# A change to a kernel

A Trainium2 kernel in raw Bass. Each change is traced through the code before it is run; then its result is given, and at the end why.

## The inputs

From the reference program:

~~~python
kernel_name = 'mk_conv_seq_d1_conv_nhwc192_r2_188ace'
~~~

The reference program's inputs, by name, type and shape:

~~~text
x: float32 [8, 64, 64, 96]
L0_conv_u_w: float32 [288, 96]
L0_conv_u_b: float32 [288]
L0_conv_v_w: float32 [288, 96]
L0_conv_v_b: float32 [288]
L0_conv_o_w: float32 [96, 288]
L0_conv_o_b: float32 [96]
L0_conv_rpe1_pos_w: float32 [256, 1]
L0_conv_rpe1_pos_b: float32 [256]
L0_conv_rpe1_lw: float32 [3, 256, 256]
L0_conv_rpe1_lb: float32 [3, 256]
L0_conv_rpe1_out_w: float32 [288, 256]
L0_conv_rpe1_out_b: float32 [288]
L0_conv_rpe2_pos_w: float32 [256, 1]
L0_conv_rpe2_pos_b: float32 [256]
L0_conv_rpe2_lw: float32 [3, 256, 256]
L0_conv_rpe2_lb: float32 [3, 256]
L0_conv_rpe2_out_w: float32 [288, 256]
L0_conv_rpe2_out_b: float32 [288]
~~~

## The kernel

This version passes the check below. Parts that the changes do not touch are left out, as marked.

~~~python
import itertools
import concourse.bass as bass
from concourse import mybir
from contextlib import ExitStack
IMAGES, HEIGHT, WIDTH, E = 8, 64, 64, 96
D = 288
RPE, LAYERS = 256, 3
EPS = 1e-8
P = 128
H = P // 2
NB = 4
STEPS = HEIGHT // 2
HALVES = IMAGES // NB
ALL_STEPS = HALVES * STEPS
KE = E + 1
NCH = 3
KW = (P, P, D - 2 * P)
REST = 3 * KW[2]
UNIT = 8
UNITS = D // UNIT
RC = RPE // P
TOK = NB * P
CH = 4
CHUNKS = STEPS // CH
PAIRS = 4
STAGES = 3
EARLY = 256
ROOT_GUESS = 0x1FBD1DF5
def tno_kernel(nc, x, x_eT, u_wT, u_b, v_wT, v_b, o_wT, o_b, pos_w, pos_b, lwT, lb, out_wT, out_b, out):
    f32, f32r, i32 = mybir.dt.float32, mybir.dt.float32r, mybir.dt.int32
    ALU, ACT, AX = mybir.AluOpType, mybir.ActivationFunctionType, mybir.AxisListType
    ctx = ExitStack()
    with ctx:
        base = -(-nc.sbuf_base // 32) * 32
        def place(name, shape, offset, dtype=f32):
            return nc.alloc_sbuf_tensor_at(name, shape, dtype, offset=base + offset)
        V_BYTES = STEPS * D * NB * 4
        v = place("v", [P, D // 2, STEPS * NB, 2], 0)
        free_rows = place("free_rows", [P, D // 2, 2, P], 0)
        def rows(first, count, width=P, partitions=slice(0, P)):
            return free_rows[partitions, first:first + count, 1, 0:width]
        CHUNK_ROWS = CH * NB
        FREE_CHUNKS = CHUNKS // 2
        LW = FREE_CHUNKS * CHUNK_ROWS
        OW = LW + 2 * LAYERS * RC * RC
        OB = OW + 2 * RC * NCH
        RH = OB + 2 * NCH
        RSQ, RIN, W_RAW = RH + 2 * RC, RH + 4 * RC, RH + 6 * RC
        X_FREE = W_RAW + 2 * NCH
        assert X_FREE + CHUNK_ROWS <= D // 2
        def lw_row(n, o, layer, c):
            return LW + ((n * RC + o) * LAYERS + layer) * RC + c
        def by_network(first):
            return rows(first, 2 * RC).rearrange("p (n c) k -> p n c k", n=2)
        r_h, r_sq, r_in = by_network(RH), by_network(RSQ), by_network(RIN)
        V = V_BYTES
        U_BYTES = D * NB * 4
# ... lines 58 to 60 left out
        XHL = [22528, 32768]
        xh = [place(f"xh{k}", [KE, TOK], V + XHL[k], f32r) for k in range(2)]
        xl = [place(f"xl{k}", [KE, TOK], V + XHL[k] + 2048, f32r) for k in range(2)]
# ... lines 64 to 68 left out
        def x_chunk(c):
            if c < FREE_CHUNKS:
                return rows(CHUNK_ROWS * c, CHUNK_ROWS, E)
            if c == FREE_CHUNKS:
# ... lines 73 to 79 stand in the diff
        x_sq = place("x_sq", [P, CH * NB, E], V + 43008)
        r_a = place("r_a", [P, 2, D], V + 50688)
        r_diag = place("r_diag", [P, 2, P], V + 52992)
        r_pos = place("r_pos", [P, P], V + 54016)
        r_ones = place("r_ones", [P, P], V + 54528)
        r_posi = place("r_posi", [P, P], V + 55040, i32)
        wo_raw = place("wo_raw", [P, NCH, E], V + 20608)
        r_pw = place("r_pw", [P, 2, 2, RC], V + 20480)
        r_lb = place("r_lb", [P, 2, LAYERS, RC], V + 20512)
        K = V + 55552
        wv = place("wv", [KE, 2, D], K, f32r)
        wu = place("wu", [KE, 2, D], K + 2304, f32r)
        wo = place("wo", [P, 5, E], K + 4608, f32r)
        minus = place("minus", [P, 1], K + 6528)
        ident = place("ident", [P, P], K + 6560)
        swap = place("swap", [P, P], K + 7072)
        rn = place("rn", [P, ALL_STEPS * NB], K + 7584)
        n_tmp = place("n_tmp", [P, 3, CH * NB + 2], K + 8608)
        assert base + K + 8832 <= nc.sbuf_usable_end
        def u_tile(half, r):
            return u_out if half or r % 2 else u_in[:, 2]
        ps = ctx.enter_context(nc.psum_tensor("ps", [P, 8, 512], f32))
# ... lines 102 to 107 stand in the diff
            return ctx.enter_context(nc.semaphore(name))
        x_first_loaded, x_all_loaded = sem("x_first_loaded"), sem("x_all_loaded")
        weights_loaded, wo_loaded, wo_split = sem("weights_loaded"), sem("wo_loaded"), sem("wo_split")
        w_split, w_lows = sem("w_split"), sem("w_lows")
        pos_loaded, rpe_loaded = sem("pos_loaded"), sem("rpe_loaded")
        zeroed, consts_ready, positions = sem("zeroed"), sem("consts_ready"), sem("positions")
        dve_chain, norm_chain = sem("dve_chain"), sem("norm_chain")
        rpe_squared, rpe_summed, rpe_diag = sem("rpe_squared"), sem("rpe_summed"), sem("rpe_diag")
        rpe_spread, rpe_normed, rpe_layer = sem("rpe_spread"), sem("rpe_normed"), sem("rpe_layer")
        a_ready, a_stored = sem("a_ready"), sem("a_stored")
        xn_loaded, squared, norms_summed, norms_ready = (
            sem("xn_loaded"), sem("squared"), sem("norms_summed"), sem("norms_ready"))
        xa_loaded = [sem(f"xa_loaded{k}") for k in range(2)]
        x_scaled, x_transposed, xh_ready, xl_ready = (
            sem("x_scaled"), sem("x_transposed"), sem("xh_ready"), sem("xl_ready"))
        projected, silu_done = sem("projected"), sem("silu_done")
        rows_set, g_rows_set = sem("rows_set"), sem("g_rows_set")
        ua_stored = [sem(f"ua_stored{k}") for k in range(2)]
        ub_stored = sem("ub_stored")
        u_loaded = [sem(f"u_loaded{k}") for k in range(CH)]
        ug_part, ug_ready, y_transposed = sem("ug_part"), sem("ug_ready"), sem("y_transposed")
        gh_ready, gl_ready = sem("gh_ready"), sem("gl_ready")
        o_projected, o_ready = sem("o_projected"), sem("o_ready")
        xe_loaded = [[sem(f"xe_loaded{h}{k}") for k in range((2, CH)[h])] for h in range(2)]
        o_stored = [[sem(f"o_stored{h}{k}") for k in range((2, CH)[h])] for h in range(2)]
        stage_loaded = [sem(f"stage_loaded{k}") for k in range(STAGES)]
        toepA_ready, toepB_ready = sem("toepA_ready"), sem("toepB_ready")
# ... lines 135 to 141 stand in the diff
        def wait(engine, semaphore, count):
            if isinstance(count, int) and count <= 0:
                return
            engine.wait_ge(semaphore, count)
        def chunks(engine, body, alone=1, after=None, tail=2):
            for c in range(alone):
                body(c, c == 0, False)
            if after:
                after()
            with engine.Fori(alone, CHUNKS - tail) as c:
                body(c, False, False)
            for c in range(CHUNKS - tail, CHUNKS):
                body(c, False, c == CHUNKS - 1)
        Y_PARTS, TILES = 3, 4
        def conv_through(engine, half, unit):
            engine.wait_ge(conv_out, Y_PARTS * (UNITS * half + unit + 1))
        block = ctx.enter_context(nc.Block())
        @block.sync
        def _(sp):
            def rows_of(half, step, steps, i):
                j, first = step // (STEPS // 2), STEPS * half + 2 * (step % (STEPS // 2))
                return x[first:first + 2 * steps].rearrange("s (q c) (j i e) -> j i c (s q) e", q=2, j=2, i=2)[j, i]
            def tokens_of(array, half, step):
                j, first = step // (STEPS // 2), STEPS * half + 2 * (step % (STEPS // 2))
                return array[first:first + 2].rearrange("s e (j m) -> j e s m", j=2)[j]
            def load_x_all(c):
# ... lines 168 to 179 stand in the diff
                                 ).then_inc(weights_loaded, 16)
            load_x_all(1)
            sp.dma_start(r_lb[:], lb).then_inc(rpe_loaded, 16)
# ... lines 183 to 203 left out
            def load_norms(j):
                sp.wait_ge(norms_summed, 1 + CHUNKS + j)
                for i in range(2):
                    sp.dma_start(x_n[H * i:H * i + H], rows_of(1, CH * j, CH, i)).then_inc(xn_loaded, 16)
# ... lines 208 to 210 left out
            def load_u(half, t, r):
                sp.dma_start(u_in[:, r % CH].rearrange("p n c -> p (n c)"),
                             u_dram[half, bass.ds(t, 1)].rearrange("s p m -> p (s m)")).then_inc(u_loaded[r % CH], 16)
# ... lines 214 to 226 left out
            def load_stage(half, n):
                k = n % STAGES
                if n >= STAGES:
                    sp.wait_ge(toepA_ready, UNITS * half + n - STAGES + 1)
                    sp.wait_ge(toepB_ready, 2 * (UNITS * half + n - STAGES + 1))
# ... lines 232 to 238 stand in the diff
                    load_x_all(c + 3)
# ... lines 240 to 246 stand in the diff
                    if 0 <= part < A_PARTS:
                        store_a(part)
# ... lines 249 to 279 stand in the diff
            def phase_b0():
                sp.wait_ge(x_transposed, STEPS + 1)
# ... lines 282 to 329 left out
        def _(pool):
# ... lines 331 to 336 left out
            for k in range(2):
                nc.gpsimd.tensor_copy(swap[:, H * k:H * k + H], ident[:, H - H * k:P - H * k]).then_inc(consts_ready, 1)
            nc.gpsimd.iota(r_posi[:], pattern=[[-1, P]], base=WIDTH - 1, channel_multiplier=0).then_inc(positions, 1)
            pool.wait_ge(positions, 1)
            nc.gpsimd.tensor_copy(r_pos[:], r_posi[:]).then_inc(positions, 1)
            def scale(xs, source, r):
# ... lines 343 to 349 stand in the diff
                pool.wait_ge(norms_ready, CHUNKS + chunk + 2)
                pool.wait_ge(xa_loaded[r % 2], 32 * loads)
                scale(STEPS + t, xa[r % 2][:], r)
# ... lines 353 to 377 stand in the diff
            for c in range(CHUNKS):
                phase_a(c, c == 0, c == CHUNKS - 1)
            def zero(tile, count):
                for k in range(2):
                    nc.gpsimd.memset(tile[H * k:H * k + H, :, H - H * k:P - H * k], 0.0).then_inc(toep_zeroed, 1)
# ... lines 383 to 423 left out
        def _(act):
            def high_x(xs, r, bank=X_BANK):
                act.wait_ge(x_transposed, xs + 1)
                wait(act, projected, PAIRS * (xs - 1))
                nc.scalar.copy(xh[r % 2][0:E], ps[0:E, bank]).then_inc(xh_ready, 1)
# ... lines 429 to 444 stand in the diff
                if k < 2:
                    nc.scalar.copy(tile[:, 2 * k], ps[:, bank]).then_inc(gh_ready, 1)
                else:
                    w = KW[2]
                    nc.scalar.copy(tile[0:w, 4], ps[0:w, bank]).then_inc(gh_ready, 1)
                    nc.scalar.copy(tile[2 * w:3 * w, 4], ps[0:w, bank]).then_inc(gh_ready, 1)
            act.wait_ge(weights_loaded, 4 * 16)
            for n, w in enumerate((wv, wu)):
                nc.scalar.copy(w[:, 0].rearrange("p (h q) -> p h q", h=NCH), rows(W_RAW + NCH * n, NCH, E, slice(0, KE))
                               ).then_inc(w_split, 1)
            high_x(0, 0)
# ... lines 456 to 471 stand in the diff
                    act.wait_ge(vt_transposed, N + 1)
                    wait(act, conv_done, N - 1)
                    nc.scalar.copy(vt[n % 2][:], ps[:, VT_BANK:VT_BANK + 2].rearrange("p b (c m) -> p (b c) m", m=P)
                                   ).then_inc(vt_ready, 1)
                def evacuate_y(n):
                    act.wait_ge(conv_done, UNITS * half + n + 1)
# ... lines 478 to 484 stand in the diff
                                       ).then_inc(conv_out, 1)
                evacuate_vt(0)
                for n in range(UNITS):
# ... lines 488 to 524 left out
        def _(dve):
            links = [0]
            def link(instruction):
                links[0] += 1
                instruction.then_inc(dve_chain, 1)
                dve.wait_ge(dve_chain, links[0])
# ... lines 531 to 544 left out
            def norms(first_step, steps, batch, layer=None):
                cols = steps * NB
                wide = cols if layer is None else cols + 2
                total, root, inv = (n_tmp[:, k, 0:wide] for k in range(3))
                small = [lambda: nc.vector.tensor_scalar(total[:, 0:cols], total[:, 0:cols], 1.0 / E, None, ALU.mult)]
                small += inverse(total, root, inv)
                small += [lambda: nc.vector.reciprocal(rn[:, bass.ds(first_step * NB, cols)], root[:, 0:cols])]
                links = len(small) - 1
                def piece(k):
                    if k == 0:
# ... lines 555 to 561 stand in the diff
                    if k == links and layer is not None:
                        link(nc.vector.reciprocal(inv[:, cols:wide], root[:, cols:wide]))
                        for n in range(2):
                            nc.vector.tensor_scalar(r_diag[:, n], ident[:], inv[:, cols + n:cols + n + 1], None,
                                                    ALU.mult).then_inc(rpe_diag, 1)
                return [lambda k=k: piece(k) for k in range(len(small))]
            def sum_squares(steps, x2, batch, squares):
# ... lines 569 to 577 stand in the diff
                return norms(STEPS + CH * j, CH, 1 + CHUNKS + j)
            def run(pieces):
                for piece in pieces:
                    piece()
            def rpe_square():
                nc.vector.tensor_tensor(out=rows(RSQ, 2 * RC), in0=rows(RH, 2 * RC), in1=rows(RH, 2 * RC), op=ALU.mult
                                        ).then_inc(rpe_squared, 1)
            def rpe_norm(layer):
# ... lines 586 to 633 stand in the diff
                for c in range(RC):
# ... lines 635 to 660 stand in the diff
                nc.vector.tensor_copy(wo[:, 0:4:2], wo_raw[:, 0:2]).then_inc(wo_split, 1)
                nc.vector.tensor_copy(wo[0:REST + 2, 4], wo_raw[0:REST + 2, 2]).then_inc(wo_split, 1)
                nc.vector.tensor_scalar(minus[bias], ident[bias, REST + 1:REST + 2], -1.0, None, ALU.mult
# ... lines 664 to 669 left out
                nc.vector.scalar_tensor_tensor(out=wo[bias, 4], in0=wo[bias, 4].bitcast(f32), scalar=minus[bias],
                                               in1=wo_raw[bias, 2], op0=ALU.mult, op1=ALU.add).then_inc(wo_split, 1)
            split_wo()
            def phase_c(half):
                def toeplitz(axis, n):
                    N = UNITS * half + n
# ... lines 676 to 689 stand in the diff
                    add_x(0, STEPS - 1, STEPS - 1, 16 * (STEPS // 2))
                dve.wait_ge(projected, PAIRS * STEPS * (half + 1))
# ... lines 692 to 695 left out
                else:
                    dve.wait_ge(ua_stored[1], 16 * (STEPS // 2))
                toeplitz(1, 1)
                for n in range(UNITS):
# ... lines 700 to 718 stand in the diff
                dve.wait_ge(gh_ready, (NCH + 1) * m + (k + 1 if k < 2 else k + 2))
# ... lines 720 to 724 left out
            def add_x(half, t, r, loads):
# ... lines 726 to 729 left out
                bank = O_BANK if half == 0 else 6 + r % 2
# ... lines 731 to 758 left out
            chunks(dve, body1)
            for t in range(STEPS - 2, STEPS):
# ... lines 761 to 798 stand in the diff
                wait(pe, xl_ready, xs)
# ... lines 800 to 817 stand in the diff
                    last = nc.tensor.transpose(columns[:, n // 2, n % 2], u_in[:, r % CH, n, k * P:k * P + KW[k]], ident[:])
                last.then_inc(y_transposed, 1)
            def project_out(m, tile, bank, free, which=range(NCH)):
                for k in which:
# ... lines 822 to 824 left out
                    if k < NCH - 1:
                        for s, (gp, wp) in enumerate(SPLIT):
                            nc.tensor.matmul(ps[0:E, bank], wo[:, 2 * k + wp], tile[:, 2 * k + gp],
                                             start=(k + s == 0), stop=False)
# ... lines 829 to 860 stand in the diff
                    wait(pe, vt_ready, N)
                    for c in range(UNIT):
                        last = nc.tensor.transpose(ps[:, VT_BANK + c // NB, (c % NB) * P:(c % NB + 1) * P],
                                                   v[:, UNIT // 2 * n + c // 2, :, c % 2], (ident, swap)[c // NB][:])
                    last.then_inc(vt_transposed, 1)
                def along_columns(n):
# ... lines 867 to 870 left out
                    for c in range(NB):
                        for i, o, b in ((0, 0, 0), (1, 1, 0), (0, 1, 1), (1, 0, 1)):
                            of, to, ch = slice(H * i, H * i + H), slice(H * o, H * o + H), NB * b + c
# ... lines 874 to 900 left out
            def body0(c, first, last):
                for r in range(CH):
                    t = CH * c + r
                    xs = STEPS + t
                    start = first and r == 0
                    banks = [Y_BANK + (NCH * r + k) % 2 for k in range(NCH)]
                    if start:
# ... lines 908 to 914 stand in the diff
                        transpose_g(0, t, r, k, banks[k], 0 if start else NCH * t + (k - 1))
                    if not start:
# ... lines 917 to 940 stand in the diff
                        project_out(STEPS + t - 1, g1[(r + 1) % 2], 6 + (r + 1) % 2, 0 if first and r < 3 else STEPS + t - 2)
# ... lines 942 to 976 left out
~~~

## The check

Each version is built for the chip and then run in the instruction-level simulator with its race detector on. The run must end, and the outputs must be finite and agree with the reference within bounds. A version can fail by a data race, a semaphore race, a deadlock, NaN or inf, wrong values, a read of memory that it has not written, or a refusal by the build. The simulator fills memory that was never written with NaN and refuses most reads of bytes that still belong to an earlier tile.

## Change 1, to the kernel above

~~~diff
--- before.py
+++ after.py
@@ -73,7 +73,9 @@
                 return free_rows[:, X_FREE:X_FREE + CHUNK_ROWS, 1, P - E:P]
             return x_late[c - FREE_CHUNKS - 1][:]
         x_n = place("x_n", [P, CH * NB, E], V + 22528)
-        stage = [place(f"stage{k}", [P, 2, H, UNIT], V + U_BYTES * k) for k in range(STAGES)]
+        stage_place = [place(f"stage{k}", [P, 2, H, UNIT], V + U_BYTES * k) for k in range(CH)]
+        STAGE_PLACES = ((0, 1, 3), (0, 1, 2))
+        stage = [[stage_place[k] for k in places] for places in STAGE_PLACES]
         toepA = [place(f"toepA{k}", [P, UNIT, H], V + (50688, 52736)[k]) for k in range(2)]
         toepB = [place(f"toepB{k}", [P, UNIT, P], V + (32768, 28672)[k]) for k in range(2)]
         vt = [place(f"vt{k}", [P, UNIT, P], V + (36864, 45056)[k]) for k in range(2)]
@@ -102,6 +104,9 @@
         X_BANK, O_BANK, Y_BANK = 6, 7, 4
         VT_BANK = 4
         SET_BANK = [0, 2]
+        A_SETS, R_BANK = 3, 7
+        def pair_banks(half, t, pair):
+            return 2 * ((PAIRS * t + pair) % A_SETS if half == 0 else pair % 2)
         u_dram = nc.dram_tensor("u_dram", (HALVES, STEPS, P, D * NB), f32, kind="Internal").ap()
         a_dram = nc.dram_tensor("a_dram", (2, UNITS, P, UNIT), f32, kind="Internal").ap()
         def sem(name):
@@ -135,7 +140,9 @@
         vt_transposed, vt_ready = sem("vt_transposed"), sem("vt_ready")
         toep_zeroed = sem("toep_zeroed")
         columns_done, conv_done, conv_out = sem("columns_done"), sem("conv_done"), sem("conv_out")
-        WARM = 30
+        FIRST = 2
+        HIGH_FROM = LAYERS + 2
+        WARM = (12, 34, 8)
         A_UNITS = 4
         A_PARTS = UNITS // A_UNITS
         RPE_LOADS = 1 + 2 * (RC + RC + 1)
@@ -168,12 +175,12 @@
                 wait(sp, x_all_loaded, 32 * c)
                 for i in range(2):
                     sp.dma_start(x_chunk(c)[H * i:H * i + H], rows_of(0, CH * c, CH, i)).then_inc(x_all_loaded, 16)
-            for first, steps, loaded in ((0, 1, x_first_loaded), (1, CH - 1, x_all_loaded)):
+            sp.dma_start(r_pw[:, 0], pos_w).then_inc(pos_loaded, 16)
+            sp.dma_start(r_pw[:, 1], pos_b).then_inc(pos_loaded, 16)
+            for first, steps, loaded in ((0, FIRST, x_first_loaded), (FIRST, CH - FIRST, x_all_loaded)):
                 for i in range(2):
                     sp.dma_start(x_chunk(0)[H * i:H * i + H, NB * first:NB * (first + steps)],
                                  rows_of(0, first, steps, i)).then_inc(loaded, 16)
-            sp.dma_start(r_pw[:, 0], pos_w).then_inc(pos_loaded, 16)
-            sp.dma_start(r_pw[:, 1], pos_b).then_inc(pos_loaded, 16)
             for n, (weight, bias) in enumerate(((v_wT, v_b), (u_wT, u_b))):
                 for array, partitions in ((weight, slice(0, E)), (bias, slice(E, KE))):
                     sp.dma_start(rows(W_RAW + NCH * n, NCH, E, partitions), array.rearrange("p (h q) -> p h q", h=NCH)
@@ -232,7 +239,7 @@
                 src = a_dram[0, n]
                 runs = bass.AP(src.tensor, src.offset, [[UNIT, H], [UNITS * P * UNIT, 2], [1, H * UNIT]])
                 for i in range(2):
-                    sp.dma_start(stage[k][H * i:H * i + H].rearrange("p a k c -> p a (k c)"), runs
+                    sp.dma_start(stage[half][k][H * i:H * i + H].rearrange("p a k c -> p a (k c)"), runs
                                  ).then_inc(stage_loaded[k], 16)
             def phase_a(c, first, last):
                 if c + 3 < CHUNKS:
@@ -240,7 +247,7 @@
                 for r in range(CH):
                     if last and r == 1:
                         sp.wait_ge(a_stored, 32 * A_PARTS)
-                        for n in range(2):
+                        for n in range(STAGES):
                             load_stage(0, n)
                     store_u(0, CH * c + r, u_tile(0, r), ua_stored[r % 2])
                     part = CH * (c - LAYERS - 1) + r
@@ -249,31 +256,27 @@
             for c in range(CHUNKS):
                 phase_a(c, c == 0, c == CHUNKS - 1)
             def phase_c(half):
-                if half == 0:
-                    sp.wait_ge(ua_stored[0], 16 * (STEPS // 2))
-                    load_stage(0, 2)
-                    sp.wait_ge(ua_stored[1], 16 * (STEPS // 2))
-                    load_norms(0)
                 for n in range(STAGES, UNITS):
                     load_stage(half, n)
-                    if half == 0 and n % 4 == 2 and 0 < n // 4 < CHUNKS:
+                    if half == 0 and n == STAGES + 1:
+                        for k in range(2):
+                            sp.wait_ge(ua_stored[k], 16 * (STEPS // 2))
+                        load_u(0, 2, 2)
+                        load_norms(0)
+                    if half == 0 and n % 4 == 3 and 0 < n // 4 < CHUNKS:
                         load_norms(n // 4)
                 if half == 0:
                     sp.wait_ge(norms_summed, 1 + 2 * CHUNKS)
                     load_xa(0, 0)
                     load_xa(1, 1)
+                else:
+                    sp.wait_ge(ub_stored, 16 * STEPS)
+                    load_u(1, 3, 3)
                 for k in range(STAGES):
                     n = UNITS - STAGES + k
                     sp.wait_ge(toepA_ready, UNITS * half + n + 1)
                     sp.wait_ge(toepB_ready, 2 * (UNITS * half + n + 1))
-                    if k == 0:
-                        if half:
-                            sp.wait_ge(ub_stored, 16 * STEPS)
-                        else:
-                            sp.wait_ge(ua_stored[1], 16 * (STEPS // 2))
-                    load_u(half, k, k)
-                sp.wait_ge(columns_done, TILES * (UNITS * half + UNITS - 1))
-                load_u(half, 3, 3)
+                    load_u(half, STAGE_PLACES[half][k], STAGE_PLACES[half][k])
                 sp.wait_ge(columns_done, TILES * (UNITS * half + UNITS))
                 for k in range((2, CH)[half]):
                     load_xe(half, k, k)
@@ -343,7 +346,7 @@
                 factor = rn[:, bass.ds(xs * NB, NB)].unsqueeze(2).to_broadcast([P, NB, E])
                 nc.gpsimd.tensor_tensor(out=xa[r % 2][:], in0=source, in1=factor, op=ALU.mult).then_inc(x_scaled, 1)
             def scale_a0(t, c, r):
-                pool.wait_ge(norms_ready, c + 2 if t else 1)
+                pool.wait_ge(norms_ready, 1 if isinstance(t, int) and t < FIRST else c + 2)
                 wait(pool, x_transposed, t - 1)
                 scale(t, x_chunk(c)[:, NB * r:NB * (r + 1)], r)
             def scale_a1(t, loads, chunk, r):
@@ -353,25 +356,28 @@
             def square(source, target):
                 nc.gpsimd.tensor_tensor(out=target, in0=source, in1=source, op=ALU.mult).then_inc(squared, 1)
             def square_a0(c, r):
-                if r == 0 or c == 0:
+                if r == 0:
                     pool.wait_ge(x_all_loaded, 32 * (c + 1))
                     pool.wait_ge(norms_summed, c + 1)
                 square(x_chunk(c)[:, NB * r:NB * (r + 1)], x_sq[:, NB * r:NB * (r + 1)])
             def square_a1(j):
                 pool.wait_ge(xn_loaded, 32 * (j + 1))
                 square(x_n[:], x_n[:])
-            scale_a0(0, 0, 0)
-            for r in range(1, CH - 1):
-                square_a0(0, r)
-            for r in range(CH - 2):
+            def split_low(n, w):
+                pool.wait_ge(w_split, n + 1)
+                nc.gpsimd.tensor_tensor(out=w[:, 1].rearrange("p (h q) -> p h q", h=NCH),
+                                        in0=rows(W_RAW + NCH * n, NCH, E, slice(0, KE)),
+                                        in1=w[:, 0].rearrange("p (h q) -> p h q", h=NCH).bitcast(f32), op=ALU.subtract
+                                        ).then_inc(w_lows, 1)
+            for t, (n, w) in enumerate(((0, wv), (1, wu))):
+                scale_a0(t, 0, t)
+                split_low(n, w)
+            for r in range(CH):
                 square_a0(1, r)
             def phase_a(c, first, last):
                 for r in range(CH):
-                    if not (first and r == 0):
+                    if not (first and r < FIRST):
                         scale_a0(CH * c + r, c, r)
-                    if first and r == 1:
-                        square_a0(1, CH - 2)
-                        square_a0(1, CH - 1)
                     if c < CHUNKS - 2:
                         for k in (((), (), (0,), (1, 2, 3)) if first else ((), (0,), (1,), (2, 3)))[r]:
                             square_a0(c + 2, k)
@@ -429,16 +435,17 @@
             def silu(xs, pair, target, source):
                 act.wait_ge(projected, PAIRS * xs + (pair + 1))
                 nc.scalar.activation(target, source, ACT.Silu).then_inc(silu_done, 1)
-            def projection(pair):
-                return ps[:, 2 * (pair % 2):2 * (pair % 2) + 2, 0:D]
+            def projection(half, t, pair):
+                bank = pair_banks(half, t, pair)
+                return ps[:, bank:bank + 2, 0:D]
             def silu_v(half, t, pair):
                 if half:
                     act.wait_ge(ug_ready, t + 1)
                 silu(STEPS * half + t, pair, v[:, :, bass.ds(t * NB + 2 * pair, 2)],
-                     projection(pair).rearrange("p n (c e) -> p c n e", e=2))
+                     projection(half, t, pair).rearrange("p n (c e) -> p c n e", e=2))
             def silu_u(half, t, pair, tile, stored, count):
                 wait(act, stored, count)
-                silu(STEPS * half + t, 2 + pair, tile[:, 2 * pair:2 * pair + 2], projection(pair))
+                silu(STEPS * half + t, 2 + pair, tile[:, 2 * pair:2 * pair + 2], projection(half, t, 2 + pair))
             def high_g(m, k, bank, tile, free):
                 act.wait_ge(y_transposed, NCH * m + (k + 1))
                 wait(act, o_projected, free)
@@ -456,16 +463,18 @@
             def phase_a(c, first, last):
                 for r in range(CH):
                     t = CH * c + r
-                    start = first and r == 0
-                    if not start and not (last and r == CH - 1):
+                    opening = first and r < FIRST
+                    if not opening and not (last and r == CH - 1):
+                        if c < HIGH_FROM:
+                            high_x(t + 1, r + 1)
+                    for pair in range(2):
+                        silu_v(0, t, pair)
+                    if opening:
                         high_x(t + 1, r + 1)
                     for pair in range(2):
-                        silu_v(0, t, pair)
-                    for pair in range(2):
-                        silu_u(0, t, pair, u_tile(0, r), ua_stored[r % 2], 16 * (2 * c + r // 2) if isinstance(c, int) else 32 * c + 16 * (r // 2))
-                    if start:
-                        high_x(1, 1)
-            chunks(act, phase_a)
+                        silu_u(0, t, pair, u_tile(0, r), ua_stored[r % 2], 16 * (2 * c + r // 2))
+            for c in range(CHUNKS):
+                phase_a(c, c == 0, c == CHUNKS - 1)
             def phase_c(half):
                 def evacuate_vt(n):
                     N = UNITS * half + n
@@ -478,7 +487,7 @@
                     bank, pair, pairs = SET_BANK[n % 2], UNIT // 2 * n, UNIT // 4
                     nc.scalar.copy(v[:, pair:pair + pairs],
                                    ps[:, bank].rearrange("p (c e m) -> p c m e", e=2, m=P)).then_inc(conv_out, 1)
-                    for i in range(2):
+                    for i in range(2 if n < UNITS - 1 else 0):
                         to, of = slice(H * i, H * i + H), slice(H - H * i, P - H * i)
                         nc.scalar.copy(v[to, pair + pairs:pair + 2 * pairs],
                                        ps[of, bank + 1].rearrange("p (c e m) -> p c m e", e=2, m=P)
@@ -555,7 +564,7 @@
                         dve.wait_ge(norms_summed, batch + 1)
                         if layer is not None:
                             dve.wait_ge(rpe_summed, layer + 1)
-                            nc.vector.tensor_scalar(total[:, cols:wide], ps[:, 7, 0:2 * P:P], 1.0 / RPE, None, ALU.mult)
+                            nc.vector.tensor_scalar(total[:, cols:wide], ps[:, R_BANK, 0:2 * P:P], 1.0 / RPE, None, ALU.mult)
                     else:
                         dve.wait_ge(norm_chain, links * batch + k)
                     small[k]().then_inc(norm_chain if k < links else norms_ready, 1)
@@ -569,9 +578,9 @@
                 dve.wait_ge(squared, squares)
                 nc.vector.reduce_sum(n_tmp[:, 0, 0:steps * NB], x2, axis=AX.X).then_inc(norms_summed, 1)
             def sum_a0(c):
-                sum_squares(CH, x_sq[:], c + 1, CH * (c + 1) - 1)
+                sum_squares(CH, x_sq[:], c + 1, CH * c)
             def sum_a1(j):
-                sum_squares(CH, x_n[:], 1 + CHUNKS + j, CH * CHUNKS + j)
+                sum_squares(CH, x_n[:], 1 + CHUNKS + j, CH * (CHUNKS - 1) + j + 1)
             def norms_a0(c, layer=None):
                 return norms(CH * c, CH, c + 1, layer)
             def norms_a1(j):
@@ -586,48 +595,35 @@
                 dve.wait_ge(rpe_spread, layer + 1)
                 for c in range(RC):
                     nc.vector.scalar_tensor_tensor(out=r_in[:, :, c], in0=r_h[:, :, c], scalar=0.0,
-                                                   in1=ps[:, 4, 0:2 * P].rearrange("p (n k) -> p n k", n=2),
+                                                   in1=ps[:, R_BANK, 0:2 * P].rearrange("p (n k) -> p n k", n=2),
                                                    op0=ALU.max, op1=ALU.mult).then_inc(rpe_normed, 1)
             def rpe_finish(layer):
                 if layer == 0:
                     dve.wait_ge(rpe_loaded, RPE_LOADS * 16)
                 dve.wait_ge(rpe_layer, layer + 1)
                 for n in range(2):
-                    if layer == LAYERS:
-                        nc.vector.tensor_copy(r_a[:, n], ps[:, 4 + n, 0:D]).then_inc(a_ready, 1)
-                    else:
-                        for c in range(RC):
-                            last = nc.vector.tensor_scalar(
-                                r_h[:, n, c], ps[:, 5, (RC * n + c) * P:(RC * n + c + 1) * P],
-                                r_lb[:, n, layer, c:c + 1], None, ALU.add)
-                if layer < LAYERS:
-                    link(last)
-                    rpe_square()
+                    for c in range(RC):
+                        last = nc.vector.tensor_scalar(
+                            r_h[:, n, c], ps[:, R_BANK, (RC * n + c) * P:(RC * n + c + 1) * P],
+                            r_lb[:, n, layer, c:c + 1], None, ALU.add)
+                link(last)
+                rpe_square()
+            def rpe_out(n):
+                dve.wait_ge(rpe_layer, LAYERS + 1 + n)
+                nc.vector.tensor_copy(r_a[:, n], ps[:, R_BANK, 0:D]).then_inc(a_ready, 1)
             def low_x(xs, r, bank=X_BANK):
                 dve.wait_ge(xh_ready, xs + 1)
                 nc.vector.tensor_tensor(out=xl[r % 2][0:E], in0=ps[0:E, bank], in1=xh[r % 2][0:E].bitcast(f32),
                                         op=ALU.subtract).then_inc(xl_ready, 1)
-            def square_x(r):
-                x_step = x_chunk(0)[:, NB * r:NB * (r + 1)]
-                return nc.vector.tensor_tensor(out=x_sq[:, NB * r:NB * (r + 1)], in0=x_step, in1=x_step, op=ALU.mult)
-            dve.wait_ge(x_first_loaded, 32)
-            link(square_x(0))
-            nc.vector.reduce_sum(n_tmp[:, 0, 0:NB], x_sq[:, 0:NB], axis=AX.X).then_inc(norms_summed, 1)
-            run(norms(0, 1, 0))
-            def split_low(n, w):
-                dve.wait_ge(w_split, n + 1)
-                nc.vector.tensor_tensor(out=w[:, 1].rearrange("p (h q) -> p h q", h=NCH),
-                                        in0=rows(W_RAW + NCH * n, NCH, E, slice(0, KE)),
-                                        in1=w[:, 0].rearrange("p (h q) -> p h q", h=NCH).bitcast(f32), op=ALU.subtract
-                                        ).then_inc(w_lows, 1)
-            split_low(0, wv)
-            dve.wait_ge(x_all_loaded, 32)
-            square_x(CH - 1).then_inc(squared, 1)
-            dve.wait_ge(squared, CH - 1)
-            nc.vector.reduce_sum(n_tmp[:, 0, 0:(CH - 1) * NB], x_sq[:, NB:CH * NB], axis=AX.X).then_inc(norms_summed, 1)
-            low_x(0, 0)
-            split_low(1, wu)
-            run(norms(1, CH - 1, 1))
+            def high_x(xs, r, bank=X_BANK):
+                dve.wait_ge(x_transposed, xs + 1)
+                dve.wait_ge(projected, PAIRS * (xs - 1))
+                nc.vector.tensor_copy(xh[r % 2][0:E], ps[0:E, bank]).then_inc(xh_ready, 1)
+            def squares_of(first, steps):
+                tiles = slice(NB * first, NB * (first + steps))
+                link(nc.vector.tensor_tensor(out=x_sq[:, tiles], in0=x_chunk(0)[:, tiles], in1=x_chunk(0)[:, tiles],
+                                             op=ALU.mult))
+                nc.vector.reduce_sum(n_tmp[:, 0, 0:steps * NB], x_sq[:, tiles], axis=AX.X).then_inc(norms_summed, 1)
             dve.wait_ge(pos_loaded, 2 * 16)
             dve.wait_ge(positions, 2)
             for n in range(2):
@@ -635,26 +631,47 @@
                     last = nc.vector.tensor_scalar(r_h[:, n, c], r_pos[:], r_pw[:, 0, n, c:c + 1],
                                                    r_pw[:, 1, n, c:c + 1], ALU.mult, ALU.add)
             link(last)
+            rpe_square()
+            dve.wait_ge(x_first_loaded, 32)
+            squares_of(0, FIRST)
+            run(norms(0, FIRST, 0))
+            dve.wait_ge(x_all_loaded, 32)
+            squares_of(FIRST, CH - FIRST)
+            low_x(0, 0)
+            opening = norms(FIRST, CH - FIRST, 1, 0)
+            run(opening[:9])
+            low_x(1, 1)
+            run(opening[9:])
             def phase_a(c, first, last):
                 networks = isinstance(c, int) and c <= LAYERS
                 for r in range(CH):
-                    if not (last and r == CH - 1):
+                    if not (last and r == CH - 1) and not (first and r == 0):
+                        if not isinstance(c, int) or c >= HIGH_FROM:
+                            high_x(CH * c + (r + 1), r + 1)
                         low_x(CH * c + (r + 1), r + 1)
                     if first and r == 0:
-                        rpe_square()
                         sum_a0(1)
                     if r == 0 and not last:
-                        pieces = norms_a0(c + 1, c if networks else None)
+                        pieces = norms_a0(c + 1, c if networks and not first else None)
                     if r < 2 and not last:
                         half_way = len(pieces) // 2
-                        run(pieces[half_way * r:half_way * (r + 1)])
+                        if first:
+                            half_way = (0, len(pieces))[r]
+                            run(pieces[0:half_way])
+                        else:
+                            run(pieces[half_way * r:half_way * (r + 1)])
                     if networks and r == 2:
                         rpe_norm(c)
                     if networks and r == 3:
-                        rpe_finish(c)
+                        if c < LAYERS:
+                            rpe_finish(c)
+                        else:
+                            rpe_out(0)
+                    if isinstance(c, int) and c == LAYERS + 1 and r == 0:
+                        rpe_out(1)
                     if r == 3 and not (isinstance(c, int) and c >= CHUNKS - 2):
                         sum_a0(c + 2)
-            chunks(dve, phase_a, LAYERS + 1)
+            chunks(dve, phase_a, LAYERS + 2)
             def split_wo():
                 w, bias = KW[2], slice(REST, REST + 2)
                 dve.wait_ge(wo_loaded, 6 * 16)
@@ -676,14 +693,14 @@
                     dve.wait_ge(stage_loaded[n % STAGES], 32 * ((UNITS // STAGES) * half + n // STAGES + 1))
                     if axis == 0:
                         nc.vector.tensor_copy(
-                            toepA[n % 2][:], stage[n % STAGES][:, axis].rearrange("p k c -> p c k")[:, :, ::-1]
+                            toepA[n % 2][:], stage[half][n % STAGES][:, axis].rearrange("p k c -> p c k")[:, :, ::-1]
                         ).then_inc(toepA_ready, 1)
                         return
                     for k in range(2):
                         rows = slice(H * k, H * k + H)
                         nc.vector.tensor_copy(
                             toepB[n % 2][rows, :, rows],
-                            stage[n % STAGES][rows, axis].rearrange("p k c -> p c k")[:, :, ::-1]
+                            stage[half][n % STAGES][rows, axis].rearrange("p k c -> p c k")[:, :, ::-1]
                         ).then_inc(toepB_ready, 1)
                 toeplitz(0, 0)
                 if half:
@@ -700,19 +717,26 @@
                     if n + 2 < UNITS:
                         dve.wait_ge(columns_done, TILES * (UNITS * half + n + 1))
                         toeplitz(0, n + 2)
-                    if half == 0 and n % 4 == 2 and n // 4 < CHUNKS:
+                    if half == 0 and n % 4 == 3 and n // 4 < CHUNKS:
                         sum_a1(n // 4)
                         pieces = iter(norms_a1(n // 4))
-                    if half == 0 and n >= 2:
+                    if half == 0 and n >= 3:
                         run(itertools.islice(pieces, 4))
                     if n + 2 < UNITS:
                         dve.wait_ge(conv_done, UNITS * half + n + 1)
                         toeplitz(1, n + 2)
                 if half == 0:
                     set_x_rows(0)
+                dve.wait_ge(conv_done, UNITS * (half + 1))
+                n = UNITS - 1
+                for i in range(2):
+                    to, of = slice(H * i, H * i + H), slice(H - H * i, P - H * i)
+                    nc.vector.tensor_copy(v[to, UNIT // 2 * n + UNIT // 4:UNIT // 2 * (n + 1)],
+                                          ps[of, SET_BANK[n % 2] + 1].rearrange("p (c e m) -> p c m e", e=2, m=P)
+                                          ).then_inc(conv_out, 1)
+                if half == 0:
                     low_x(STEPS, 0)
             def set_rows(half, tiles):
-                dve.wait_ge(conv_done, UNITS * (half + 1))
                 for tile in tiles:
                     nc.vector.memset(tile[REST:REST + 2, 4].bitcast(f32), 1.0).then_inc(g_rows_set, 1)
             def low_g(m, k, bank, tile):
@@ -761,38 +785,38 @@
                 add_x(1, t, t, 16 * CHUNKS)
         @block.tensor
         def _(pe):
-            def rpe_part(layer, r):
-                if r == 0:
-                    if layer == 0:
-                        pe.wait_ge(rpe_loaded, RPE_LOADS * 16)
-                        pe.wait_ge(zeroed, 2)
-                    pe.wait_ge(rpe_squared, layer + 1)
-                    for n in range(2):
+            def rpe_sums(layer):
+                pe.wait_ge(rpe_squared, layer + 1)
+                for n in range(2):
+                    for c in range(RC):
+                        last = nc.tensor.matmul(ps[:, R_BANK, n * P:n * P + 1], r_sq[:, n, c], r_ones[:, 0:1],
+                                                start=(c == 0), stop=(c == RC - 1))
+                last.then_inc(rpe_summed, 1)
+            def rpe_spreads(layer):
+                pe.wait_ge(rpe_diag, 2 * (layer + 1))
+                for n in range(2):
+                    last = nc.tensor.matmul(ps[:, R_BANK, n * P:(n + 1) * P], r_ones[:], r_diag[:, n],
+                                            start=True, stop=True)
+                last.then_inc(rpe_spread, 1)
+            def rpe_layers(layer):
+                if layer == 0:
+                    pe.wait_ge(rpe_loaded, RPE_LOADS * 16)
+                pe.wait_ge(rpe_normed, RC * (layer + 1))
+                for n in range(2):
+                    for o in range(RC):
                         for c in range(RC):
-                            last = nc.tensor.matmul(ps[:, 7, n * P:(n + 1) * P], r_sq[:, n, c], r_ones[:],
+                            last = nc.tensor.matmul(ps[:, R_BANK, (RC * n + o) * P:(RC * n + o + 1) * P],
+                                                    free_rows[:, lw_row(n, o, layer, c), 1], r_in[:, n, c],
                                                     start=(c == 0), stop=(c == RC - 1))
-                    last.then_inc(rpe_summed, 1)
-                elif r == 2:
-                    pe.wait_ge(rpe_diag, 2 * (layer + 1))
-                    for n in range(2):
-                        last = nc.tensor.matmul(ps[:, 4, n * P:(n + 1) * P], r_ones[:], r_diag[:, n],
-                                                start=True, stop=True)
-                    last.then_inc(rpe_spread, 1)
-                elif r == 3:
-                    pe.wait_ge(rpe_normed, RC * (layer + 1))
-                    for n in range(2):
-                        if layer < LAYERS:
-                            for o in range(RC):
-                                for c in range(RC):
-                                    last = nc.tensor.matmul(ps[:, 5, (RC * n + o) * P:(RC * n + o + 1) * P],
-                                                            free_rows[:, lw_row(n, o, layer, c), 1], r_in[:, n, c],
-                                                            start=(c == 0), stop=(c == RC - 1))
-                        else:
-                            for c in range(RC):
-                                nc.tensor.matmul(ps[:, 4 + n, 0:D], r_in[:, n, c], rows(OW + NCH * (RC * n + c), NCH, E),
-                                                 start=(c == 0), stop=False)
-                            last = nc.tensor.matmul(ps[:, 4 + n, 0:D], r_ones[0:1], rows(OB + NCH * n, NCH, E, slice(0, 1)), start=False, stop=True)
-                    last.then_inc(rpe_layer, 1)
+                last.then_inc(rpe_layer, 1)
+            def rpe_result(n):
+                pe.wait_ge(rpe_normed, RC * (LAYERS + 1))
+                wait(pe, a_ready, n)
+                for c in range(RC):
+                    nc.tensor.matmul(ps[:, R_BANK, 0:D], r_in[:, n, c], rows(OW + NCH * (RC * n + c), NCH, E),
+                                     start=(c == 0), stop=False)
+                nc.tensor.matmul(ps[:, R_BANK, 0:D], r_ones[0:1], rows(OB + NCH * n, NCH, E, slice(0, 1)),
+                                 start=False, stop=True).then_inc(rpe_layer, 1)
             SPLIT = ((0, 0), (1, 0), (0, 1))
             def transpose_x(xs, r, bank=X_BANK):
                 pe.wait_ge(x_scaled, xs + 1)
@@ -800,18 +824,22 @@
                 for n in range(NB):
                     last = nc.tensor.transpose(ps[0:E, bank, n * P:(n + 1) * P], xa[r % 2][:, n], ident[:])
                 last.then_inc(x_transposed, 1)
-            def project(xs, r, pair):
+            def project(half, xs, r, pair):
                 pe.wait_ge(xl_ready, xs + 1)
-                wait(pe, silu_done, PAIRS * xs + (pair - 1))
+                wait(pe, silu_done, PAIRS * xs + pair + 1 - (A_SETS if half == 0 else 2))
                 w = (wv, wu)[pair // 2]
+                bank = pair_banks(half, xs, pair)
                 for n in range(2 * (pair % 2), 2 * (pair % 2) + 2):
                     for k, (xp, wp) in enumerate(SPLIT):
-                        last = nc.tensor.matmul(ps[:, n, 0:D], (xh, xl)[xp][r % 2][:, n * P:(n + 1) * P],
+                        last = nc.tensor.matmul(ps[:, bank + n % 2, 0:D], (xh, xl)[xp][r % 2][:, n * P:(n + 1) * P],
                                                 w[:, wp], start=(k == 0), stop=(k == len(SPLIT) - 1))
                 last.then_inc(projected, 1)
-            def transpose_g(half, t, r, k, bank, free):
+            def transpose_g(half, t, r, k, bank, free, early=False):
                 m = STEPS * half + t
-                pe.wait_ge(ug_ready, m + 1)
+                if early:
+                    pe.wait_ge(ug_part, half + 1)
+                else:
+                    pe.wait_ge(ug_ready, m + 1)
                 wait(pe, gl_ready, free)
                 columns = ps[0:KW[k], bank].rearrange("p (s i q c) -> p s q i c", s=2, i=2, q=2)
                 for n in range(NB):
@@ -829,32 +857,42 @@
                     else:
                         nc.tensor.matmul(ps[0:E, bank], wo[0:REST + 2, 4], tile[0:REST + 2, 4],
                                          start=False, stop=True).then_inc(o_projected, 1)
+            def warm(count):
+                for _ in range(count):
+                    nc.tensor.transpose(ps[:, VT_BANK, 0:P], ident[:], ident[:])
             pe.wait_ge(consts_ready, 3)
-            for _ in range(WARM):
-                nc.tensor.transpose(ps[:, O_BANK, 0:P], ident[:], ident[:])
+            warm(WARM[0])
+            pe.wait_ge(zeroed, 2)
+            rpe_sums(0)
+            warm(WARM[1])
             transpose_x(0, 0)
+            warm(WARM[2])
             pe.wait_ge(rows_set, 4)
             pe.wait_ge(w_lows, 1)
             def phase_a(c, first, last):
                 for r in range(CH):
                     t = CH * c + r
-                    start = first and r == 0
-                    if start:
-                        for pair in range(PAIRS):
-                            if pair == 2:
-                                pe.wait_ge(w_lows, 2)
-                            project(t, r, pair)
-                    if not (last and r == CH - 1):
+                    opening = first and r < FIRST
+                    if not opening and not (last and r == CH - 1):
                         transpose_x(t + 1, r + 1)
-                    networks = isinstance(c, int) and c <= LAYERS
-                    if networks and not (first and r < 2):
-                        rpe_part(c, r)
-                    if not start:
-                        for pair in range(PAIRS):
-                            project(t, r, pair)
-                    if first and r == 1:
-                        rpe_part(0, 0)
-            chunks(pe, phase_a, LAYERS + 1)
+                    if c <= LAYERS and r == 0 and c:
+                        rpe_sums(c)
+                    if c <= LAYERS and r == 2:
+                        rpe_spreads(c)
+                    if c < LAYERS and r == 3:
+                        rpe_layers(c)
+                    if c == LAYERS and r == 3:
+                        rpe_result(0)
+                    if c == LAYERS + 1 and r == 0:
+                        rpe_result(1)
+                    for pair in range(PAIRS):
+                        if first and r == 0 and pair == 2:
+                            pe.wait_ge(w_lows, 2)
+                        project(0, t, r, pair)
+                        if opening and pair == 1:
+                            transpose_x(t + 1, r + 1)
+            for c in range(CHUNKS):
+                phase_a(c, c == 0, c == CHUNKS - 1)
             def phase_c(half):
                 def transpose_v(n):
                     N = UNITS * half + n
@@ -908,7 +946,7 @@
                         pe.wait_ge(rows_set, 6)
                         for pair in range(2):
                             conv_through(pe, 0, UNITS - 2 + pair)
-                            project(xs, r, pair)
+                            project(1, xs, r, pair)
                     elif not (last and r == CH - 1):
                         transpose_x(xs + 1, r + 1)
                     for k in range(2):
@@ -917,24 +955,27 @@
                         if first and r == 1:
                             pe.wait_ge(rows_set, 8)
                         for pair in range(2):
-                            project(xs, r, pair)
+                            project(1, xs, r, pair)
                     transpose_g(0, t, r, 2, banks[2], NCH * t + 1)
-                    project(xs, r, 2)
+                    project(1, xs, r, 2)
                     if start:
                         pe.wait_ge(g_rows_set, 1)
                         pe.wait_ge(wo_split, 6)
                     project_out(t, g, O_BANK, t, range(2))
-                    project(xs, r, 3)
+                    project(1, xs, r, 3)
                     project_out(t, g, O_BANK, t, (2,))
                     if start:
                         transpose_x(xs + 1, 1)
             def body1(c, first, last):
                 for r in range(CH):
                     t = CH * c + r
-                    if first and r == 0:
-                        conv_through(pe, 1, UNITS - 1)
+                    start = first and r == 0
+                    if start:
+                        conv_through(pe, 1, UNITS - 2)
                     for k in range(NCH):
-                        transpose_g(1, t, r, k, NCH * (r % 2) + k, 0 if first and r < 2 else NCH * (STEPS - 2) + NCH * t + (k + 1))
+                        if start and k == 2:
+                            conv_through(pe, 1, UNITS - 1)
+                        transpose_g(1, t, r, k, NCH * (r % 2) + k, 0 if first and r < 2 else NCH * (STEPS - 2) + NCH * t + (k + 1), start and k < 2)
                     if first and r == 1:
                         pe.wait_ge(g_rows_set, 3)
                     if not (first and r == 0):
~~~

### Trace

1. Hunks in order.
 - Stage tiles: four places at `V + U_BYTES * k`; half 0 uses (0,1,3), half 1 uses (0,1,2).
 - `A_SETS`, `R_BANK`, `pair_banks`: phase A projects into bank pairs 0, 2, 4; the RPE network moves to bank 7.
 - `FIRST`, `HIGH_FROM`, `WARM`: opening of two steps, a high-part hand-over, three warm-ups.
 - SP: position loads first, first x load of two steps, three early stages, `load_u` 2 and 3 moved, norms loads moved from n%4==2 to 3.
 - Pool: `split_low` moves here; all four squares of chunk 1; new `squared` counts.
 - ACT: `projection(half, t, pair)`; phase A unrolled; last `evacuate_y` loses its two half copies.
 - DVE: bank 7 reads, `rpe_out`, `high_x` from c=5, new opening, two copies of the last conv unit with `conv_out`.
 - PE: RPE parts split, three-set projection, `early` transposes, `conv_through(pe, 1, UNITS - 2)`.

2. Three projection sets. Pair g = 4·xs + pair waits for `silu_done` of PAIRS·xs + pair + 1 − 3 = g − 2, so pair g − 3, the last user of the set, is done. For g=3 the wait is 1; for g=64 it is 62; for g=127 it is 125. ACT issues v 0, v 1, u 0, u 1 in that order, and `silu_u` passes `2 + pair`. Pairs 124 to 127 use banks 2, 4, 0, 2. Half 1 keeps `pair % 2` and g − 1. Closed by `A_SETS if half == 0 else 2`.

3. Does the opening deadlock? DVE `norms(0, FIRST, 0)` gives `norms_ready` 1; Pool scales step 0, then `split_low(0)`, scales step 1. PE: `rpe_sums(0)` needs `rpe_squared` 1, issued first by DVE. `transpose_x(0)`, ACT `high_x(0)`, DVE `low_x(0,0)` follow. PE projects pairs 0 and 1, then `transpose_x(1)` needs `x_scaled` 2 and `xl_ready` 1. ACT does two `silu_v`, then `high_x(1)`; DVE `low_x(1,1)` follows, then `opening[9:]` gives `norms_ready` 2, which Pool's step 2 waits for. Pool's chunk 1 squares need `norms_summed` 2, given by `squares_of(FIRST, ...)`. No cycle.

4. Counts of squares. Pool alone increments now: chunk c ends at 4c, matching `CH * c`; after chunk 7 it is 28, and `CH * (CHUNKS - 1) + j + 1` is 29 for j=0. `norms_summed` is 1, 2, then c+2, so 9 at c=7, as `load_norms(0)` expects. At c=0 DVE runs all norm pieces in r=1, before `sum_a0(2)` rewrites `n_tmp` in r=3. Closed.

5. RPE in bank 7. Sums wait `rpe_squared` (1 to 4); spreads wait `rpe_diag` 2(layer+1), after DVE has read the sums; layers wait `rpe_normed`; the next sums wait a square issued after `link(last)`. `rpe_layer` reaches 3, then 4 and 5 by `rpe_result`, as `rpe_out` expects; `rpe_result(1)` waits `a_ready` 1. That last part now runs at t=16 and reads `free_rows`, which aliases v from step 16. `silu_v(0,16,0)` waits for projected 65, issued by PE behind those matmuls; the Trainium skill (TensorE) says MATMULs start and complete in program order. Closed.

6. High parts. ACT handles xs up to 20 (c ≤ 4, r=3); DVE starts at xs=21 with c=5, which is the `Fori` trip. `xh_ready` then has two producers, but DVE's first increment comes after its `low_x(20)` waited for 21, and ACT's next, for xs=32, follows PE's wait for `xl_ready` 32. The bank 6 read is legal for VectorE. Closed.

7. `split_low` on Pool has SBUF operands only, and PE waits `w_lows` 1 and 2. No PSUM operand, so it closes.

8. Stages. Half 0 leaves u slot 2 alone, so three stages load at c=7, r=1. The places of `x_late` and `u_out` are left out, so slot 3's earlier tenant cannot be checked. At the end n=33, 34, 35 free places 0, 1, 3 and `load_u` uses the same list; slot 2 is loaded after both `ua_stored`. Half 1 loads slot 3 after `ub_stored`, with its stages in 0, 1, 2; the preceding `toepA_ready` waits put all of body0's reads behind it.

9. Norm loads. SP loads j at n=4 for j=0, then n=7, 11, ..., 31. DVE sums j at n=3, 7, ..., 31. SP at n=7 waits for `sum_a1(0)` at DVE n=3, which needs stage 5, loaded before. For j=7 the pieces have n=31 to 35. No cycle.

10. The last conv unit. `conv_out` was incremented by ACT alone, three per unit, in unit order. Now, for n=35, ACT gives one and DVE gives two:
 `dve.wait_ge(conv_done, UNITS * (half + 1))` and then two `tensor_copy(...).then_inc(conv_out, 1)`.
 Does anything order these two after ACT's three increments for unit 34? DVE's printed wait right before them is `conv_done` 36, a PE count. PE's unit 35 writes banks 2 and 3, so its reuse needs unit 33's evacuation (102), not unit 34's.

11. Could the VT path order it? Unit 35 needs `vt_ready` 36. ACT starts with `evacuate_vt(0)` before the loop, and `evacuate_vt(N)` waits `conv_done` N − 1 while `evacuate_y(n)` waits n + 1; for N=35 that is 34 against 35 for `evacuate_y(34)`. The weaker wait fits vt 35 being copied before y 34; the loop body is left out. In that order vt 35 is ready while y 34 is still pending. `set_x_rows(0)` is left out too, and half 1 has not even that call.

12. Who waits in between? In body0's opening `conv_through(pe, 0, UNITS - 2 + pair)` waits with pair 0 for 3·35 = 105. The intended meaning is that unit 34 has left banks 0 and 1, which `project(1, xs, r, 0)` overwrites. After unit 33 the count is 102. ACT may have given one of unit 34's three (103) and DVE both of unit 35's (105): the wait passes while ACT still reads bank 1 and writes v. Half 1 repeats it: `conv_through(pe, 1, UNITS - 2)` waits for 213, with DVE's two increments among the candidates. The final waits of 108 and 216 count everything and are sound.

13. Is it only theoretical? ACT's unit 34 copies usually end while PE runs unit 35, so values may well be right, but the 105 threshold can be met by different sets of increments from two engines. The race detector is on, and this precedes any bad value.

14. Remaining places: `early` transposes wait `ug_part` half + 1, whose producers are left out; the third still waits `conv_through(pe, 1, UNITS - 1)` and `ug_ready`.

15. Weighing: openings, counts, banks and RPE order close. The one fault found is `conv_out` with two unordered producers and an intermediate wait of 105, met first at the start of body0. The forecast is a semaphore race; the bank overwrite behind it would be the resulting data race. Doubt remains because the ACT loop body and `set_x_rows` are left out.

Verdict before the run: it fails with a semaphore race (chance of passing: 30 in 100).

### Result

The version failed with a semaphore race.

~~~text
SemaphoreRace: PE (I-7556) waits for semaphore $172 conv_out >= 105, which can be met by Activation (I-2192) (incremented it to 103), Activation (I-2193) (incremented it to 104), Activation (I-2194) (incremented it to 105) and also by Activation (I-2192) (incremented it to 103), Activation (I-2193) (incremented it to 104), Activation (I-2194) (incremented it to 105), Activation (I-2199) (incremented it to 108): on hardware the wait may pass after either.
~~~

## Trying a fix

Step 12 found it: PE's wait for conv_out >= 105 is meant to count Activation's I-2192 to I-2194 for unit 34. DVE's two unordered increments let other sets meet 105. DVE must first wait for unit 34's evacuation.

~~~diff
--- before.py
+++ after.py
@@ -729,4 +729,5 @@
                     set_x_rows(0)
                 dve.wait_ge(conv_done, UNITS * (half + 1))
+                conv_through(dve, half, UNITS - 2)
                 n = UNITS - 1
                 for i in range(2):
~~~

DVE now increments only after 105, or 213 in half 1, so of each half's increments PE's intermediate waits count ACT's alone. Unit 35's ACT increment follows those in ACT's order; the waits for 108 and 216 still count all. ACT's unit 34 copies need only conv_done from PE, so no cycle is seen. The remaining risk is a hidden race, likely in the early transposes or stage places that rest on left-out lines. Chance of passing: 83 in 100.

The patched version passed the check.

The run confirms that DVE's wait for 105 removes the reported race in half 0. The wait for 213 gives the same order in half 1, for which no message had been printed; the patched version was not run on a chip. It is a cure. It gives up the overlap of DVE's two copies with ACT's evacuation of unit 34. "ACT's unit 34 copies need only conv_done from PE" is too narrow: ACT's queue also holds `evacuate_vt`, which waits for `vt_transposed`, also from PE.

## Why change 1 failed

The rule comes from the message: different sets of increments must not be able to meet one wait. An increment outside the counted set is safe if ordered after the wait or after the counted increments. Before the change ACT alone incremented `conv_out`, so its own order gave the second. After it, the printed lines hold DVE's two increments behind `conv_done`, and that puts them after neither; the patch gives the second again.

Chip harm is possible, not run: in half 1, 210 plus one ACT and two DVE increments is 213, so PE could overwrite bank 1 under ACT's read, which the Trainium skill's PSUM page calls a collision. The left-out ACT lines settle whether that order can arise.

The trace in hindsight. Steps 10 to 12 decided it, and their numbers hold on a recount: 102 after unit 33, then 105, 213 in half 1, totals 108 and 216. Step 12's set, one ACT and two DVE increments, is not one the message lists; both listed sets hold all three increments up to 105. In half 0 `project` also waits for `xl_ready` 33, hence for `high_x` of step 32, whose place in ACT's order is not printed.

Step 11 rested on the left-out ACT loop body, step 8 partly on left-out tile places, step 14 on the left-out `ug_part` producers. The patched version keeps those places unchanged and passed, which closes the doubts of steps 8 and 14 for the simulator; whether step 11's order can arise stays open.

To carry over. When part of a job moves to another engine but keeps its `then_inc` on the old semaphore, list every wait on that semaphore below the final total and check whether the new engine's increments can stand in for the ones meant.
